# A change to a kernel

A Trainium2 kernel in raw Bass. Each change is traced through the code before it is run; then its result is given, and at the end why.

## The inputs

From the reference program:

~~~python
kernel_name = 'mk_adaln_ffn_d2_seqx_r8_12a081'
~~~

The reference program's inputs, by name, type and shape:

~~~text
x: float32 [8, 128, 512]
itok_B_2_6: int32 [8]
itok_B_0_23: int32 [8]
L0_cond_W_gate: float32 [1376, 512]
L0_cond_W_up: float32 [1376, 512]
L0_cond_W_down: float32 [512, 1376]
L0_cond_A_gate: float32 [1, 16, 16, 512]
L0_cond_B_gate: float32 [1, 16, 1376, 16]
L0_cond_A_up: float32 [1, 16, 16, 512]
L0_cond_B_up: float32 [1, 16, 1376, 16]
L0_cond_A_down: float32 [1, 16, 16, 1376]
L0_cond_B_down: float32 [1, 16, 512, 16]
L0_ffn_gate_w: float32 [1792, 512]
L0_ffn_gate_su: float32 [1792, 4]
L0_ffn_gate_sv: float32 [4, 512]
L0_ffn_up_w: float32 [1792, 512]
L0_ffn_up_su: float32 [1792, 4]
L0_ffn_up_sv: float32 [4, 512]
L0_ffn_down_w: float32 [512, 1792]
L0_ffn_down_su: float32 [512, 4]
L0_ffn_down_sv: float32 [4, 1792]
L1_cond_W: float32 [512, 512]
L1_cond_b: float32 [512]
L1_cond_lora_As: float32 [32, 512, 16]
L1_cond_lora_Bs: float32 [32, 16, 512]
L1_ffn_gate_q: int32 [1792, 512]
L1_ffn_gate_s: float32 [1792, 4]
L1_ffn_up_q: int32 [1792, 512]
L1_ffn_up_s: float32 [1792, 4]
L1_ffn_down_q: int32 [512, 1792]
L1_ffn_down_s: float32 [512, 14]
~~~

## The kernel

This version passes the check below. Parts that the changes do not touch are left out, as marked.

~~~python
from collections import namedtuple
from contextlib import ExitStack
import concourse.bass as bass
from concourse import mybir
F32 = mybir.dt.float32
F32R = mybir.dt.float32r
I32 = mybir.dt.int32
ALU = mybir.AluOpType
ACT = mybir.ActivationFunctionType
P = 128
H = 512
HK = H // P
# ... lines 13 to 17 left out
R = 16
RB = BC * R
F0 = 1376
F1 = 1792
F0_TAIL = F0 - F0 // P * P
NKD = (F0 + P - 1) // P
SR = 4
WT = 1024
ACT_TILES = 7
NT1 = F1 // P
# ... lines 28 to 32 left out
PACK = F1 + H
CUT = 6
BA = CUT * 2 * P
BB = 2 * F0 + H - BA
BP = 2 * P
NBP = NKD + H // BP
PAIRS = NB // 2
PT = TOK // PAIRS
PR = 2 * R
# ... lines 42 to 44 left out
Phase = namedtuple("Phase", "name kind layer part tiles first t0 s0 g0 d0 loads prep")
def plan_phases():
    steps = [
# ... lines 48 to 51 left out
        ("ffn0 gate/up a", "gate_up", "ffn0", 0, 7, 0, 1, "scale"),
        ("ffn0 down a", "down", "ffn0", 0, HK, 0, 1, "scale"),
        ("ffn0 gate/up b", "gate_up", "ffn0", 1, 7, 7, 1, "scale"),
        ("ffn0 down b", "down", "ffn0", 1, HK, 7, 1, "scale"),
# ... lines 56 to 59 left out
    for name, kind, layer, part, tiles, first, loads, prep in steps:
        s0 += name == "ffn0 gate/up a"
        phases.append(Phase(name, kind, layer, part, tiles, first, t0, s0, g0, d0, loads, prep))
# ... lines 63 to 69 left out
Raw = namedtuple("Raw", "slot count before")
def plan_raw(phases):
    raw, counts, holder = {}, [0, 0, 0], [None, None, None]
    for ph in phases:
        for j in range(ph.tiles):
# ... lines 75 to 82 left out
            raw[ph.name, j] = Raw(slot, counts[slot], holder[slot])
            holder[slot] = ph.t0 + j
    return raw
Scales = namedtuple("Scales", "m before done")
PAIR_FIRST = (2, 4)
def plan_scales(phases):
    scales, m, done = {}, 0, 0
    for ph in phases:
        if ph.prep != "scale":
# ... lines 92 to 102 left out
def plan_groups():
    gate_up = [("g", 0, "a"), ("g", 1, "v"), ("u", 0, "a"), ("g", 2, "v"), ("u", 1, "v"), ("u", 2, "a"), ("u", 3, "v"), ("g", 3, "v")]
    groups = []
    def add(n, name, k, by):
        last = groups[-1] if groups else None
        ea, ev = (last.ea, last.ev) if last else (0, 0)
        groups.append(Group(n, name, k, by, len(groups), ea + (by == "a"), ev + (by == "v")))
    for part in range(2):
        n = part * (ACT_TILES + HK)
        for j in range(ACT_TILES):
            for name, k, by in gate_up:
                add(n + j, name, k, by)
        n += ACT_TILES
        for o, ks in ((0, range(5)), (1, range(5)), (2, range(3)), (0, (5,)), (1, (5,)), (0, (6,)), (1, (6,)), (2, range(3, 7)), (3, range(7))):
            for k in ks:
                if (part, o) == (1, HK - 1):
                    add(n + o, "l", k, "a" if k == 0 else "v")
                else:
                    add(n + o, "d", k, "a" if k in (0, 2) else "v")
    return groups
def adaln_ffn(nc, d, out):
    phases = plan_phases()
    following = dict(zip(phases, phases[1:]))
    raw_of, scales_of = plan_raw(phases), plan_scales(phases)
    rounds = max(x.m for x in scales_of.values()) + 1
# ... lines 128 to 130 left out
    with ExitStack() as ctx:
        at = {}
        def place(name, shape, dt, offset):
            return nc.alloc_sbuf_tensor_at(name, shape, dt, offset=offset)
# ... lines 135 to 137 left out
        def sem(name):
            return ctx.enter_context(nc.semaphore(name))
        KB = 1024
        at["top"] = (nc.sbuf_base + 63) // 64 * 64
        for name, size in (("h", 32 * KB), ("xp", 16 * KB), ("act_hi", ACT_TILES * 4 * KB), ("act_lo", ACT_TILES * 4 * KB),
                           ("w", 24 * KB), ("gated", 4 * KB), ("lora0", 11 * KB + BB * PAIRS * 4),
                           ("t", 8 * KB), ("t_hi", 4 * KB), ("mask", 2 * KB), ("pack", 4 * (F1 + 3 * H)), ("lora_b1", 8 * KB), ("small", 896)):
# ... lines 145 to 162 left out
        b1_hi = place("b1_hi", [P, PAIRS, H], F32R, at["lora0"] + 4 * KB)
        b1_rows = place("b1_rows", [P, PAIRS, H], F32R, at["lora_b1"])
        b1_raw = place("b1_raw", [P, PAIRS, H], F32, at["lora_b1"])
# ... lines 166 to 179 left out
        b_down = place("b_down", [P, PAIRS, H], F32R, at["act_hi"] + 20 * KB)
# ... lines 181 to 189 left out
        last_cut = 4 * P
        last_hi, last_lo = ([place(f"last_{part}{n}", [P, size], F32R, where) for n, (size, where) in
                             enumerate(zip((last_cut, ACT_TILES * P - last_cut), places))]
                            for part, places in (("hi", (at["w"] + 10 * KB, at["w"] + 14 * KB)), ("lo", (at["lora0"] + 36 * KB, at["mask"]))))
        down_sum = place("down_sum", [P, 3, TOK], F32, at["t"])
        down_more = [place(f"down_more{n}", [P, TOK], F32, x) for n, x in enumerate((at["lora_b1"], at["lora_b1"] + 4 * KB, at["h"] + 28 * KB))]
        w_int = place("w_int", [P, 2, WT], I32, at["w"] + 16 * KB)
# ... lines 197 to 203 stand in the diff
        a_gu_hi = place("a_gu_hi", [P, HK, CH, 2, BC, R], F32R, at["act_lo"] + 16 * KB)
        a_gu_lo = place("a_gu_lo", [P, HK, CH, 2, BC, R], F32R, at["act_lo"] + 20 * KB)
        b_hi = place("b_hi", [P, 2, PAIRS, BP], F32R, at["lora_b1"])
        short_hi = place("short_hi", [P, H], F32R, at["act_lo"] + 24 * KB)
        short_part = place("short_part", [P, H], F32, at["act_lo"] + 26 * KB)
        small = at["small"]
        ids0 = place("ids0", [1, NB], I32, small)
        ids1 = place("ids1", [1, NB], I32, small + 32)
        bias = place("bias", [P, HK], F32, small + 64)
        row_id = place("row_id", [P, 4], I32, small + 96)
        silu_first = place("silu_first", [P, 1], F32, small + 192)
        sel = place("sel", [P, 12], F32, small + 128)
# ... lines 216 to 220 left out
        ps_m = ctx.enter_context(nc.psum_tensor("ps_m", [P, WT], F32))
        ps_gate, ps_up, ps_down = ([ps[:, c * CT:(c + 1) * CT] for c in range(CH)] for ps in (ps_gates, ps_ups, ps_downs))
        group_banks = [ps_gates, ps_m, ps_downs, ps_ups]
# ... lines 224 to 235 left out
        pack_zero, pack_in = sem("pack_zero"), sem("pack_in")
# ... lines 237 to 247 left out
        pack_hi_done, pack_step, pack_ready = sem("pack_hi_done"), sem("pack_step"), sem("pack_ready")
        m_ready = sem("m_ready")
        w_prod = sem("w_prod")
# ... lines 251 to 278 left out
        def chunk(c):
            return slice(c * CT, (c + 1) * CT)
        def ds(start, size):
            return bass.ds(start, size)
# ... lines 283 to 286 left out
        def k_rows(ph, k):
            return F0_TAIL if ph.name == "cond down b" and k == k_count(ph) - 1 else P
        def k_count(ph):
            return {"cond": (CUT, NKD - CUT)[ph.part], "cond1": HK}.get(ph.layer, ACT_TILES)
        def columns(ph):
            return WT if ph.kind == "gate_up" else k_count(ph) * P
# ... lines 293 to 296 left out
        def raw_weights(ph, j):
            if (ph.name, j) not in raw_of:
                return w_raw_first[:, :]
            s = raw_of[ph.name, j].slot
            return w_raw_third[:, :] if s == 2 else w_raw[:, s, :]
        def b_piece(ph, j):
            return ph.first + j
        def piece_cols(p):
# ... lines 305 to 307 left out
            return slice(start, start + (2 * F0_TAIL if p == NKD - 1 else BP))
        def by_copy(p):
            return p < len(b_copied)
        def piece_rows(p):
            return (b_rows, piece_cols(p)) if p < NKD else (b_down, slice((p - NKD) * BP, (p - NKD + 1) * BP))
        def next_piece(ph, j):
            p = {"cond gate/up a": j + 2, "cond down a": CUT + j - 1, "cond gate/up b": CUT + j + 3}[ph.name]
            first, last = (3, CUT) if ph.name == "cond gate/up a" else (CUT, NBP)
            return p if first <= p < last else None
        def pair_tokens(pair):
            return slice(pair * PT, (pair + 1) * PT)
        def quarter(n):
            return slice(n * PR, (n + 1) * PR)
        def unit_banks(ph, i, jj, c):
            if ph is phases[0] and isinstance(i, int) and 2 * i + jj == 1:
                return [ps[:, :] for ps in ps_down] if c == 0 else [ps_m[:, chunk(g)] for g in range(2)]
# ... lines 324 to 339 left out
        rest_quarters = [(last_bank(n)[:, 0:CT // 2], slice(CT + part * CT // 2, CT + (part + 1) * CT // 2))
# ... lines 341 to 353 left out
        def last_part(part):
            return slice(0, last_cut) if part == 0 else slice(last_cut, ACT_TILES * P)
# ... lines 356 to 364 left out
        def tile_steps(eng, ph, step, in_loop=True, peeled=0):
# ... lines 366 to 379 left out
        def w_prod_count(ph, i, jj):
            return scales_of[ph.name, 2 * i + jj].done
# ... lines 382 to 385 left out
        pieces = (slice(0, 4 * P), slice(4 * P, 8 * P), slice(8 * P, 14 * P))
# ... lines 387 to 413 left out
        def first_phase_weights(prepare, j, slot_free=lambda count: None):
            first = phases[0]
            if j == 1:
                slot_free(CH * 2)
                prepare(first, 1, 1)
            elif j > 2:
                slot_free(CH * j)
                prepare(*((first, (j + 1) // 2, (j + 1) % 2) if j + 1 < first.tiles else (following[first], 0, 0)))
        def load_a_gu(eng, b):
            e = eng.value_load(ids0[0:1, b:b + 1], min_val=0, max_val=d["a_gu"].shape[0] - 1)
            eng.dma_start(a_gu_raw[:, b, :], d["a_gu"][ds(e, 1)].rearrange("a p n -> (a p) n")).then_inc(a_gu_in[b // BC], 16)
        def load_b(eng, b, part, done):
            e = eng.value_load(ids0[0:1, b:b + 1], min_val=0, max_val=d["b0"].shape[0] - 1)
            row = 3 * PR + b % 2 * R
            n, start = (BA, 0) if part == 0 else (BB, BA)
            eng.dma_start(b_raw[row:row + R, b // 2, 0:n],
                          d["b0"][ds(e, 1)].rearrange("a r n -> (a r) n")[:, start:start + n]).then_inc(done, 16)
        block = ctx.enter_context(nc.Block())
        @block.sync
        def _(sp):
            def load_tile(ph, i, jj):
# ... lines 435 to 440 left out
                if ph.kind == "gate_up":
                    f = ph.first + 2 * i + jj
# ... lines 443 to 446 left out
                    sp.dma_start(w_raw[:, s, :], d["cond_gu"][ds(f, 1)].rearrange("a p n -> (a p) n")).then_inc(raw_in[s], 16)
# ... lines 448 to 454 left out
                        sp.dma_start(w_raw[0:F0_TAIL, s, main:n], d["cond_dn_tail"][o]).then_inc(raw_in[s], 16)
                elif ph.layer == "cond1":
                    sp.dma_start(w_raw[:, s, 0:n], d["cond1_w"][o]).then_inc(raw_in[s], 16)
                else:
                    sp.dma_start(w_raw[:, s, 0:n], d["ffn0_dn"][ph.part, o]).then_inc(raw_in[s], 16)
            def load_seven(ph, j):
                here = raw_of[ph.name, j]
                if here.before is not None:
                    sp.wait_ge(w_ready, here.before)
                if here.slot == 2:
                    sp.wait_ge(pack_ready, 4)
                    sp.wait_ge(down_ready, ph.d0)
                sp.dma_start(raw_weights(ph, j), d["ffn0_gu"][ph.first + j]).then_inc(raw_in[here.slot], 16)
            for n, item in enumerate(start):
                if n == 2:
                    sp.dma_start(ids0[:, :], d["ids0"]).then_inc(ids_in[0], 16)
                if item[0] == "w":
                    half = slice(item[1] * HK * P, (item[1] + 1) * HK * P)
                    sp.dma_start(w_raw[:, 0, half], d["cond_gu"][0][:, half]).then_inc(w_first_in[item[1]], 16)
                else:
                    _, c, k = item
# ... lines 476 to 483 left out
            for ph in phases:
# ... lines 485 to 501 left out
                if ph is phases[0]:
# ... lines 503 to 505 left out
                    for c in range(CH):
                        sp.wait_ge(t_hi_rows, c + 1)
                        sp.dma_start(t_rows[quarter(1), :, chunk(c)].bitcast(F32), t_rows[quarter(0), :, chunk(c)].bitcast(F32)).then_inc(t_copied[c], 16)
                        sp.wait_ge(t_lo_rows_done, c + 1)
                        sp.dma_start(t_rows[quarter(3), :, chunk(c)].bitcast(F32), t_rows[quarter(2), :, chunk(c)].bitcast(F32)).then_inc(t_copied[c], 16)
# ... lines 511 to 524 left out
                else:
                    for o in range(ph.tiles):
                        load_tile(ph, o // 2, o % 2)
                        if ph.name == "cond1" and o < 2:
                            sp.wait_ge(b1_ready, 2 * o + 2)
                            pairs_of = slice(2 * o, 2 * o + 2)
# ... lines 531 to 548 left out
            for o in (0, 1, 3):
                for c in range(CH):
# ... lines 551 to 554 left out
                    tokens = chunk(c) if (o, c) != (HK - 1, 1) else slice(CT, CT + CT // 2)
# ... lines 556 to 560 left out
        def _(pool):
# ... lines 562 to 575 left out
                pool.wait_ge(mask_ready, n + 1)
            nc.gpsimd.iota(row_id[:, 0:1], [[0, 1]], base=0, channel_multiplier=1).then_inc(rows_ready, 1)
            pool.wait_ge(start_lo, len(start))
            for b in range(NB):
                e = pool.value_load(ids0[0:1, b:b + 1], min_val=0, max_val=d["a_dn"].shape[0] - 1)
                full = (NKD - 1) * R
                pool.dma_start(a_dn_raw[:, b, 0:full], d["a_dn"][ds(e, 1)].rearrange("a p n -> (a p) n")).then_inc(a_dn_in, 16)
                pool.dma_start(a_dn_raw[0:F0_TAIL, b, full:full + R],
# ... lines 584 to 593 stand in the diff
            pool.wait_ge(ids_in[1], 16)
            def seven_sums(ph, j):
                q = tile_of(ph, j)
                raw, low = raw_weights(ph, j), w7_total[j % 2]
                pool.wait_ge(w_prod, w_prod_count(ph, 0, j))
                if j == 1:
                    pool.wait_ge(down_ready, ph.d0)
                if q == 3:
                    pool.wait_ge(w_summed, 3 * q)
                pool.wait_ge(seven_done, 7 * (q if j == 0 else q - 1))
                half = raw.rearrange("p (r h n) -> p r h n", r=2, h=2)
                nc.gpsimd.tensor_tensor(low[:, pieces[1]].rearrange("p (r n) -> p r n", r=2), half[:, :, 0],
                                        half[:, 0:1, 1].to_broadcast([P, 2, 2 * P]), ALU.add).then_inc(w_summed, 1)
                nc.gpsimd.tensor_tensor(low[:, 12 * P:14 * P], raw[:, 4 * P:6 * P], raw[:, 6 * P:8 * P], ALU.add).then_inc(w_summed, 1)
                nc.gpsimd.tensor_tensor(low[:, 8 * P:12 * P], raw[:, 0:4 * P], raw[:, 4 * P:8 * P], ALU.subtract).then_inc(w_summed, 1)
# ... lines 609 to 632 left out
            for b in range(NB):
                e = pool.value_load(ids1[0:1, b:b + 1], min_val=0, max_val=d["a1"].shape[0] - 1)
                pool.dma_start(a1_raw[:, b, :], d["a1"][ds(e, 1)].rearrange("a p n -> (a p) n")).then_inc(a1_in, 16)
                row = 3 * PR + b % 2 * R
                pool.dma_start(b1_raw[row:row + R, b // 2, :], d["b1"][ds(e, 1)].rearrange("a r n -> (a r) n")).then_inc(b1_in, 16)
            def unit_join(u):
                part, j = divmod(u, ACT_TILES)
                pool.wait_ge(dve_read, group_of[part * (ACT_TILES + HK) + j, "u", 3].ev)
                nc.gpsimd.tensor_tensor(up_sum[:, u % 3, :], up_sum[:, u % 3, :], up_more[:, u % 2, :], ALU.add).then_inc(up_done, 1)
            def unit_product(u):
                pool.wait_ge(gate_done, u + 1)
                pool.wait_ge(up_done, u + 1)
                tokens = chunk(1) if (u + 1) % ACT_TILES else slice(0, TOK)
                gate = gate_sum[:, u % 4, tokens]
                nc.gpsimd.tensor_tensor(gate, gate, up_sum[:, u % 3, tokens], ALU.mult).then_inc(half_done[1], 1)
# ... lines 648 to 651 left out
            def more_sum(part, o):
# ... lines 653 to 658 left out
                nc.gpsimd.tensor_tensor(here, here, down_more[m % 3][:, :], ALU.add).then_inc(more_added, 1)
            def rest_sum(part, o):
# ... lines 661 to 664 left out
                if m < 2 * HK - 2:
                    nc.gpsimd.tensor_tensor(here, here, down_sum[:, m % 3, :], ALU.add).then_inc(out_sum, 1)
                    return
                for c in range(CH):
                    nc.gpsimd.tensor_tensor(here[:, chunk(c)], here[:, chunk(c)], down_sum[:, m % 3, chunk(c)], ALU.add).then_inc(out_sum, 1)
# ... lines 670 to 686 left out
        def _(act):
            def integers(n):
                cols = slice(0, stored_columns(n))
                act.wait_ge(int_in[int_slot(n)], 16 * (n // 2 + 1))
                if n == 0:
                    act.wait_ge(m_ready, rounds)
                if n > 2:
                    act.wait_ge(group_ready, last_group(n - 3) + 1)
                nc.scalar.activation(w_q[:, n % 3, cols], w_int[:, int_slot(n), cols], ACT.Copy).then_inc(int_done, 1)
            def tile_hi(ph, i, jj):
                s, n = slot(ph, jj, i), slice(0, columns(ph))
                if ph.prep == "split":
                    act.wait_ge(raw_in[s], raw_count(ph, i, jj))
                else:
                    act.wait_ge(w_prod, w_prod_count(ph, i, jj))
                nc.scalar.activation(w_hi[:, s, n], w_raw[:, s, n], ACT.Copy).then_inc(w_hi_done, 1)
            def hi_of_b(p):
                cols = piece_cols(p)
                n = cols.stop - cols.start
# ... lines 706 to 712 left out
                raw = b_raw[quarter(3), :, cols]
                rows, to = piece_rows(p)
                nc.scalar.activation(b_hi[quarter(3), p % 2, :, 0:n], raw, ACT.Copy)
                last = nc.scalar.activation(rows[quarter(0), :, to], raw, ACT.Copy)
                if not by_copy(p):
                    last = nc.scalar.activation(rows[quarter(2), :, to], raw, ACT.Copy)
                last.then_inc(b_hi_done, 1)
            def hi_of_t(base, c, nets):
# ... lines 721 to 723 left out
                for g in range(nets):
                    for half in range(2):
                        for row in (0, 1) if nets == 1 else (0,):
                            last = nc.scalar.activation(t_rows[quarter(row), g, pair_tokens(2 * c + half)],
                                                        gated[quarter(2 * g + half), c, pair_tokens(half)], ACT.Copy)
                last.then_inc(t_hi_rows, 1)
            def hi_of_b1(pair):
                act.wait_ge(b1_in, 16 * NB)
                raw = b1_raw[quarter(3), pair, :]
                nc.scalar.activation(b1_hi[quarter(3), pair, :], raw, ACT.Copy)
                nc.scalar.activation(b1_rows[quarter(0), pair, :], raw, ACT.Copy).then_inc(b1_hi_done, 1)
# ... lines 735 to 738 left out
                                         a1_raw[:, c * BC:(c + 1) * BC, :].rearrange("p b (k r) -> p k b r", r=R),
                                         ACT.Copy).then_inc(a1_hi_done, 1)
            def hi_of_a_dn():
                act.wait_ge(a_dn_in, 16 * 2 * NB)
                for c in range(CH):
                    for rows, k0, k1 in ((P, 0, NKD - 1), (F0_TAIL, NKD - 1, NKD)):
                        nc.scalar.activation(a_dn[0:rows, k0:k1, c, 0:RB].rearrange("p k (b r) -> p k b r", r=R),
# ... lines 746 to 752 stand in the diff
                m = widths(ph, i, jj)
                for c in range(CH):
                    n = ph.g0 + CH * (2 * i + jj) + c
                    act.wait_ge(gate_ready, n + 1)
                    if not isinstance(i, int) or n >= CH:
                        act.wait_ge(act_ready, n - 1)
                    nc.scalar.activation(gated[0:m, c, :], unit_banks(ph, i, jj, c)[0][0:m, :], ACT.Silu).then_inc(silu_done, 1)
# ... lines 760 to 764 left out
            def gate_up_hi(ph, i, jj, c):
                m = widths(ph, i, jj)
                act.wait_ge(prod_done, ph.g0 + CH * (2 * i + jj) + c + 1)
                nc.scalar.activation(act_hi[0:m, ds(2 * i + jj, 1), chunk(c)].rearrange("p a n -> p (a n)"),
# ... lines 769 to 777 left out
            def scaled(g, out_):
                act.wait_ge(group_ready, g.m + 1)
                nc.scalar.activation(out_, group_bank(g), ACT.Copy, scale=group_scale(g)).then_inc(act_read, 1)
# ... lines 781 to 818 left out
            def x_high(n, k):
# ... lines 820 to 825 left out
                nc.scalar.activation(x_part(x_hi[n], k), x_value(n, k), ACT.Copy, scale=-1.0 if n == 7 else 1.0).then_inc(x_hi_done, 1)
# ... lines 827 to 829 left out
            def piece_hi(ph, j, piece):
                q = tile_of(ph, j)
                if piece == 0:
                    act.wait_ge(w_prod, w_prod_count(ph, 0, j))
                    if j == 0 and q > 0:
                        act.wait_ge(seven_done, 7 * q)
                    value = raw_weights(ph, j)[:, 2 * P:6 * P]
# ... lines 837 to 893 left out
            def small_t(base, scale):
                for c in range(CH):
                    act.wait_ge(t_sums, base + c + 1)
                    nc.scalar.activation(gated[0:RB, c, :], ps_m[RB:2 * RB, chunk(c)], ACT.Copy, scale=scale).then_inc(t_lo_rows, 1)
# ... lines 898 to 904 left out
            for item in start:
                if item[0] == "w":
                    half = slice(item[1] * HK * P, (item[1] + 1) * HK * P)
# ... lines 908 to 1022 left out
        def _(dve):
            chain = [0]
            def link(ins):
                chain[0] += 1
                ins.then_inc(sel_step, 1)
                dve.wait_ge(sel_step, chain[0])
            def lo(out_, value, hi):
                return nc.vector.tensor_tensor(out_, value, hi.bitcast(F32), ALU.subtract)
            def tile_product(ph, i, jj):
                raw, n = raw_weights(ph, 2 * i + jj), columns(ph)
# ... lines 1033 to 1045 stand in the diff
                dve.wait_ge(w_hi_done, ph.t0 + 2 * i + jj)
                lo(w_lo[:, s, n], w_raw[:, s, n], w_hi[:, s, n]).then_inc(w_ready, 1)
            def lo_of_b(p):
                cols = piece_cols(p)
                dve.wait_ge(b_hi_done, p + 1)
                raw, hi = b_raw[quarter(3), :, cols], b_hi[quarter(3), p % 2, :, 0:cols.stop - cols.start]
                rows, to = piece_rows(p)
                if by_copy(p):
                    lo(rows[quarter(1), :, to], raw, hi).then_inc(b_ready, 1)
                    return
                lo(rows[quarter(1), :, to], raw, hi).then_inc(b_step, 1)
                dve.wait_ge(b_step, p + 1 - sum(by_copy(n) for n in range(p)))
                lo(rows[quarter(3), :, to], raw, hi).then_inc(b_ready, 1)
            def lo_of_t(base, c, nets):
                dve.wait_ge(t_hi_done, base + c + 1)
                for g in range(nets):
                    for half in range(2):
                        rows, cols = quarter(2 * g + half), pair_tokens(half)
                        for row in (2, 3) if nets == 1 else (2,):
                            last = lo(t_rows[quarter(row), g, pair_tokens(2 * c + half)], gated[rows, c, cols], t_hi[rows, c, cols])
                last.then_inc(t_lo_rows_done, 1)
            def lo_of_b1(pair):
                dve.wait_ge(b1_hi_done, pair + 1)
                raw, hi = b1_raw[quarter(3), pair, :], b1_hi[quarter(3), pair, :]
                lo(b1_rows[quarter(1), pair, :], raw, hi).then_inc(b1_ready, 1)
# ... lines 1071 to 1075 left out
            def lo_of_a_dn():
                n = 0
                for c in range(CH):
                    for rows, k0, k1 in ((P, 0, NKD - 1), (F0_TAIL, NKD - 1, NKD)):
                        n += 1
                        dve.wait_ge(a_dn_hi_done, n)
                        hi, low = (a_dn[0:rows, k0:k1, c, x * RB:(x + 1) * RB].rearrange("p k (b r) -> p k b r", r=R) for x in range(2))
                        lo(low, a_dn_raw[0:rows, c * BC:(c + 1) * BC, k0 * R:k1 * R].rearrange("p b (k r) -> p k b r", r=R),
                           hi).then_inc(a_dn_ready, 1)
            def pack_rows():
# ... lines 1086 to 1101 stand in the diff
                dve.wait_ge(pack_step, 1)
# ... lines 1103 to 1115 stand in the diff
                    n = ph.g0 + CH * (2 * i + jj) + c
                    dve.wait_ge(silu_done, n + 1)
                    dve.wait_ge(up_ready, n + 1)
                    nc.vector.tensor_tensor(gated[0:m, c, :], gated[0:m, c, :], unit_banks(ph, i, jj, c)[1][0:m, :], ALU.mult).then_inc(prod_done, 1)
                    if not ready_together(ph, i, jj):
                        gate_up_lo(ph, i, jj, c)
                if ready_together(ph, i, jj):
                    for c in range(CH):
                        gate_up_lo(ph, i, jj, c)
            def gate_up_lo(ph, i, jj, c):
                m, j = widths(ph, i, jj), ds(2 * i + jj, 1)
# ... lines 1127 to 1129 left out
            def added(g, here):
                dve.wait_ge(group_ready, g.m + 1)
                return nc.vector.scalar_tensor_tensor(out=here, in0=group_bank(g), scalar=group_scale(g), in1=here,
                                                      op0=ALU.mult, op1=ALU.add)
            def unit_product(u):
# ... lines 1135 to 1137 left out
                nc.vector.tensor_tensor(gate, gate, up_sum[:, u % 3, chunk(0)], ALU.mult).then_inc(half_done[0], 1)
# ... lines 1139 to 1171 left out
            def last_tile(n, m):
# ... lines 1173 to 1177 left out
                for k, before, to in ((3, 2, here), (4, 1, both), (5, 3, here), (6, 4, both)):
                    dve.wait_ge(dve_read, group_of[n, "l", before].ev)
                    added(group_of[n, "l", k], to).then_inc(dve_read, 1)
                dve.wait_ge(dve_read, group_of[n, "l", 6].ev)
                nc.vector.tensor_tensor(here, here, both, ALU.add).then_inc(last_sum, 1)
                for n, (bank, tokens) in enumerate(rest_quarters):
                    dve.wait_ge(rest_ready, n + 1)
                    rest = xp[:, HK - 1, tokens]
                    nc.vector.tensor_tensor(rest, rest, bank, ALU.add).then_inc(last_sum, 1)
            def last_weights():
# ... lines 1188 to 1190 left out
                nc.vector.tensor_tensor(weights, weights, wide, ALU.mult).then_inc(last_scaled, 1)
# ... lines 1192 to 1195 left out
            def x_sum(n, k):
                c_of = {6: ((0, 0), (0, 1)), 4: ((1, 0), (0, 0)), 3: ((0, 1), (1, 1)), 1: ((0, 0), (1, 1)), 7: ((1, 0), (1, 1))}
                first, second = (x_block(half, c, k) for half, c in c_of[n])
                tiles = 2 * CH if n == 6 else CH * (2 + k) + (1 if n == 4 else CH)
                dve.wait_ge(sum_done, named["cond down b"].d0 + tiles)
                nc.vector.tensor_tensor(x_part(x_total[n], k), first, second, ALU.subtract if n in (3, 4) else ALU.add).then_inc(x_summed, 1)
            def x_low(n, k):
                dve.wait_ge(x_hi_done, x_count(n, k))
                low, value, hi = x_part(x_lo[n], k), x_value(n, k), x_part(x_hi[n], k)
                if n == 7:
                    nc.vector.scalar_tensor_tensor(out=low, in0=value, scalar=-1.0, in1=hi.bitcast(F32),
                                                   op0=ALU.mult, op1=ALU.subtract).then_inc(x_ready, 1)
                else:
                    lo(low, value, hi).then_inc(x_ready, 1)
            def piece_lo(ph, j, piece):
                q, cols = tile_of(ph, j), pieces[piece]
# ... lines 1212 to 1215 left out
                value = w7_total[j % 2][:, cols] if piece else raw_weights(ph, j)[:, 2 * P:6 * P]
                lo(w7_lo[j % 2][:, cols], value, w7_hi[j % 2][:, cols]).then_inc(w_ready if piece == 2 else piece_ready, 1)
            def block_sums(ph, j, part):
                raw, low = raw_weights(ph, j), w7_total[j % 2]
                half = raw.rearrange("p (r h n) -> p r h n", r=2, h=2)
                if part == 0:
                    nc.vector.tensor_tensor(low[:, pieces[1]].rearrange("p (r n) -> p r n", r=2), half[:, :, 0],
                                            half[:, 0:1, 1].to_broadcast([P, 2, 2 * P]), ALU.add).then_inc(w_summed, 1)
                elif part == 1:
                    nc.vector.tensor_tensor(low[:, 12 * P:14 * P], raw[:, 4 * P:6 * P], raw[:, 6 * P:8 * P], ALU.add).then_inc(w_summed, 1)
                else:
                    nc.vector.tensor_tensor(low[:, 8 * P:12 * P], raw[:, 0:4 * P], raw[:, 4 * P:8 * P], ALU.subtract).then_inc(w_summed, 1)
            def first_weights(ph):
                dve.wait_ge(first_raw_in, 16)
                dve.wait_ge(m_ready, 1)
                raw = w_raw_first[:, :]
                nc.vector.tensor_tensor(raw, raw, ps_gates[:, :], ALU.mult).then_inc(w_prod, 1)
                dve.wait_ge(w_prod, 1)
# ... lines 1234 to 1237 left out
            def seven_products(ph, j):
                dve.wait_ge(gate0_silu, tile_of(ph, j) + 1)
                dve.wait_ge(up0_done, tile_of(ph, j) + 1)
                nc.vector.tensor_tensor(up0[j % 2][:, :], up0[j % 2][:, :], gate0[j % 2][:, :], ALU.mult).then_inc(prod_done, 1)
                dve.wait_ge(gate1_silu, tile_of(ph, j) + 1)
                bank = seven_banks[j % 2][1]
                nc.vector.tensor_tensor(gate1[j % 2][:, :], gate1[j % 2][:, :], bank[:, :], ALU.mult).then_inc(prod_done, 1)
            def seven_gate1(ph, j):
# ... lines 1246 to 1252 left out
                nc.vector.tensor_tensor(gate1[j % 2][:, :], bank[:, :], more[:, :], ALU.add).then_inc(gate1_done, 1)
# ... lines 1254 to 1258 left out
            def seven_up0(ph, j):
# ... lines 1260 to 1262 left out
                nc.vector.tensor_tensor(up0[j % 2][:, :], bank[:, :], part_sum[j % 2][:, :], ALU.add).then_inc(up0_done, 1)
            def seven_tile(ph, j, nxt):
# ... lines 1265 to 1270 left out
                elif before_pair(ph, j):
                    if q != 1:
                        pair_product(ph, j + 1, 0)
# ... lines 1274 to 1277 left out
                else:
                    dve.wait_ge(down_ready, ph.d0)
                    dve.wait_ge(w_prod, 2)
# ... lines 1281 to 1285 left out
                nc.vector.tensor_tensor(e[:, :], bank_a[:, :], d[:, :], ALU.add).then_inc(part_done, 1)
                if before_pair(ph, j):
                    pair_product(ph, j + 1, 1)
                    if q == 1:
                        dve.wait_ge(w_prod, w_prod_count(ph, 0, 2))
# ... lines 1291 to 1308 left out
                if q == 0:
                    pair_product(ph, j + 2, 0)
# ... lines 1311 to 1324 left out
            def down_tile(ph, o, chunks=range(CH)):
                for c in chunks:
# ... lines 1327 to 1331 left out
                    elif ph.name == "cond1":
                        if o > 0:
                            dve.wait_ge(h_ready, h_seen(ph) + CH * (o - 1) + c + 1)
                        nc.vector.tensor_scalar(gated[:, c, :], down_bank(ph, o, c)[:, :], bias[:, o:o + 1], None, ALU.add).then_inc(sum_done, 1)
                    else:
                        nc.vector.tensor_tensor(here, here, down_bank(ph, o, c)[:, :], ALU.add).then_inc(sum_done, 1)
# ... lines 1338 to 1346 left out
            def small_t(base, scale):
                n = base - CH
                for c in range(CH):
                    dve.wait_ge(t_lo_rows, n + c + 1)
                    nc.vector.scalar_tensor_tensor(out=gated[0:RB, c, :], in0=ps_m[0:RB, chunk(c)], scalar=scale,
                                                   in1=gated[0:RB, c, :], op0=ALU.mult, op1=ALU.add).then_inc(t_added, 1)
                    dve.wait_ge(t_added, n + c + 1)
                    nc.vector.tensor_tensor(gated[0:RB, c, :], gated[0:RB, c, :], seg_mask[0:RB, :], ALU.mult).then_inc(t_masked, 1)
# ... lines 1355 to 1359 left out
            for n, item in enumerate(start):
                dve.wait_ge(start_hi, n + 1)
                if item[0] == "w":
                    half = slice(item[1] * HK * P, (item[1] + 1) * HK * P)
# ... lines 1364 to 1374 left out
            for c in range(CH):
                dve.wait_ge(t_sums, c + 1)
                nc.vector.scalar_tensor_tensor(out=gated[:, c, :], in0=ps_m[:, chunk(c)], scalar=0.5, in1=seg_mask[:, :],
                                               op0=ALU.mult, op1=ALU.mult).then_inc(t_masked, 1)
# ... lines 1379 to 1498 left out
        def _(pe):
            def sums(ps, m, s, col, ks, rhs_hi, rhs_lo, rows=lambda k: P, before=lambda k: None, start=True, stop=False):
                last = None
                for n, k in enumerate(ks):
                    before(k)
                    r = rows(k)
                    cols = slice(col + k * P, col + k * P + m)
                    nc.tensor.matmul(ps[0:m, :], w_hi[0:r, s, cols], rhs_hi(k, r), start=start and n == 0, stop=False)
                    nc.tensor.matmul(ps[0:m, :], w_hi[0:r, s, cols], rhs_lo(k, r), start=False, stop=False)
                    last = nc.tensor.matmul(ps[0:m, :], w_lo[0:r, s, cols], rhs_hi(k, r), start=False,
                                            stop=stop and n == len(ks) - 1)
                return last
            def adapters(ps, m, b, col, g, c):
                for half in range(2):
                    pair = 2 * c + half
                    last = nc.tensor.matmul(ps[0:m, pair_tokens(half)], b[:, pair, col:col + m], t_rows[:, g, pair_tokens(pair)],
                                            start=False, stop=half == 1)
                return last
            def adapter_t(c, a_cols, ks, rhs_hi, rhs_lo, rows=lambda k: P, start=True, stop=True):
                last = None
                for n, k in enumerate(ks):
                    r = rows(k)
                    nc.tensor.matmul(ps_m[:, chunk(c)], a_cols(k)[0:r, :], rhs_hi(k, r), start=start and n == 0, stop=False)
                    last = nc.tensor.matmul(ps_m[:, chunk(c)], a_cols(k)[0:r, :], rhs_lo(k, r), start=False,
# ... lines 1523 to 1552 stand in the diff
                pe.wait_ge(w_ready, ph.t0 + 2 * i + jj)
                for c in range(CH):
                    n = ph.g0 + CH * (2 * i + jj) + c
                    for g, (ps, read, ready) in enumerate(((ps_gate, silu_done, gate_ready), (ps_up, prod_done, up_ready))):
                        if not isinstance(i, int) or n >= CH:
                            pe.wait_ge(read, n - 3 if ph is phases[0] and 2 * i + jj == 2 else n - 1)
                        def input_ready(k, c=c, g=g):
                            if g == 0 and ph.name == "ffn0 gate/up a" and jj == 0 and isinstance(i, int) and i == 0:
                                pe.wait_ge(h_ready, CH * k + c + 1)
                        last = sums(ps[c], m, s, g * HK * P, range(HK), lambda k, r, c=c: h_hi[0:r, k, chunk(c)],
                                    lambda k, r, c=c: h_lo[0:r, k, chunk(c)], before=input_ready, stop=ph.layer != "cond")
                        if ph.layer == "cond":
                            last = gate_up_adapters(ps[c], m, ph, 2 * i + jj, g, c)
                        last.then_inc(ready, 1)
            def seven_free(q, n):
                before = bank_before(q)
                if (q, n) == (1, 3):
                    pe.wait_ge(gate1_done, 1)
                if n == 2 and before is not None:
                    pe.wait_ge(up0_done, before + 1)
                elif n == 3 and before is not None:
                    pe.wait_ge(prod_done, products_done(named["cond1"], 0) - CH * (2 * ACT_TILES - before - 1))
                elif n == 1 and before is not None:
                    pe.wait_ge(gate1_done, before + 1)
# ... lines 1577 to 1586 left out
            def seven_tile(ph, j):
# ... lines 1588 to 1591 left out
                for n in seven_order(q):
# ... lines 1593 to 1598 left out
                    for k in range(HK // 2):
                        if q == 0:
                            pe.wait_ge(x_ready, x_count(n, k))
                        cols = slice(seven_cols(n) + k * P, seven_cols(n) + (k + 1) * P)
                        nc.tensor.matmul(banks[n][:, :], w7_hi[s][:, cols], x_hi[n][:, k, :], start=not more and k == 0, stop=False, skip_group_check=more)
                        nc.tensor.matmul(banks[n][:, :], w7_hi[s][:, cols], x_lo[n][:, k, :], start=False, stop=False, skip_group_check=more)
                        last = nc.tensor.matmul(banks[n][:, :], w7_lo[s][:, cols], x_hi[n][:, k, :], start=False, stop=k == 1, skip_group_check=more)
                    last.then_inc(seven_done, 1)
                    if n == 1 and before_pair(ph, j):
                        pair_scales(ph, j + 1, 1)
            def gate_up_adapters(ps, m, ph, j, g, c):
# ... lines 1610 to 1614 left out
                return adapters(ps, m, b_rows, piece_cols(b_piece(ph, j)).start + g * m, g, c)
            def unit_base(ph, j, c):
                s = slot(ph, j, 0)
                for g, ps in enumerate(unit_banks(ph, 0, j, c)):
# ... lines 1619 to 1621 left out
                    last = sums(ps, P, s, g * HK * P, range(HK), lambda k, r, c=c: h_hi[:, k, chunk(c)],
                                lambda k, r, c=c: h_lo[:, k, chunk(c)], before=input_ready)
                if j == 0:
                    last.then_inc(base_done, 1)
            def first_tiles(ph):
                for c in range(CH):
                    unit_base(ph, 0, c)
                for c in range(CH):
                    pe.wait_ge(a_gu_ready, 2 * (c + 1))
                    for k in range(HK):
                        a_h, a_l = (a[:, k, c].rearrange("p g b r -> p (g b r)") for a in (a_gu_hi, a_gu_lo))
                        for n, (a, x) in enumerate(((a_h, h_hi), (a_h, h_lo), (a_l, h_hi))):
                            last = nc.tensor.matmul(ps_m[:, chunk(c)], a, x[:, k, chunk(c)], start=k == 0 and n == 0,
# ... lines 1635 to 1643 left out
            def unit_adapters(ph, j, c):
                for g, (ps, ready) in enumerate(zip(unit_banks(ph, 0, j, c), (gate_ready, up_ready))):
                    gate_up_adapters(ps, P, ph, j, g, c).then_inc(ready, 1)
# ... lines 1647 to 1657 left out
            def last_rest():
                pe.wait_ge(last_ready, 2)
                for n, (bank, tokens) in enumerate(rest_quarters):
                    if n == 1:
                        pe.wait_ge(act_read, groups[-ACT_TILES].ea)
                    for k in range(ACT_TILES):
                        part = int(k * P >= last_cut)
                        cols = slice(k * P - part * last_cut, (k + 1) * P - part * last_cut)
                        hi, low = (act[:, k, tokens] for act in (act_hi, act_lo))
                        nc.tensor.matmul(bank, last_hi[part][:, cols], hi, start=k == 0, stop=False)
                        nc.tensor.matmul(bank, last_hi[part][:, cols], low, start=False, stop=False)
                        last = nc.tensor.matmul(bank, last_lo[part][:, cols], hi, start=False, stop=k == ACT_TILES - 1)
                    last.then_inc(rest_ready, 1)
            def bank_free(g):
# ... lines 1672 to 1675 left out
                before = groups[len(groups) - ACT_TILES - len(group_banks) + g.k // 2 if g.name == "l" else g.m - len(group_banks)]
                if before.by == "a":
                    pe.wait_ge(act_read, before.ea)
                else:
                    pe.wait_ge(dve_read, before.ev)
            def down_base(ph, o, c):
# ... lines 1682 to 1690 left out
                g0 = ph.g0 - CH * k_count(ph)
                ks = range(k_count(ph))
# ... lines 1693 to 1700 left out
                return sums(down_bank(ph, o, c), P, s, 0, ks, lambda k, r: hi[0:r, k, chunk(c)],
                            lambda k, r: lo[0:r, k, chunk(c)], rows=lambda k: k_rows(ph, k), before=input_ready,
# ... lines 1703 to 1722 left out
            def t_down(ph, c):
                ks = range(k_count(ph))
                pe.wait_ge(a_dn_ready, 4)
                pe.wait_ge(act_ready, ph.g0 - CH + c + 1)
                last = adapter_t(c, lambda k: a_dn[:, ph.first + k, c, :], ks, lambda k, r: act_hi[0:r, k, chunk(c)],
                                 lambda k, r: act_lo[0:r, k, chunk(c)], rows=lambda k: k_rows(ph, k), start=ph.part == 0, stop=ph.part == 1)
# ... lines 1729 to 1731 left out
            for n in range(WARM):
                nc.tensor.matmul(ps_m[:, 0:CT], warm[:, 0:P], warm[:, :], start=n == 0, stop=n == WARM - 1)
            for ph in phases:
                def step(i, jj, nxt, ni, njj, ph=ph):
                    if nxt is not None and nxt.prep == "scale" and not has_adapters(ph) and (ph.name, 2 * i + jj) != ("ffn0 gate/up a", 0):
                        if before_pair(ph, 2 * i + jj):
                            pair_scales(ph, 2 * i + jj + 1, 0)
# ... lines 1739 to 1802 left out
def _lay_out(i):
# ... lines 1804 to 1812 left out
    cut = CUT * P
    half = F1 // 2
# ... lines 1815 to 1820 left out
    factors = np.stack([
# ... lines 1822 to 1824 left out
    s_up = i["L1_ffn_up_s"].reshape(F1 // P, P, HK).transpose(0, 2, 1)[:, UQ:]
# ... lines 1826 to 1828 left out
    arrays = {
        "x": i["x"].reshape(TOK, H).T.reshape(HK, P, TOK),
# ... lines 1831 to 1841 left out
        "factors": factors,
        "ffn0_gu": gate_up(i["L0_ffn_gate_w"], i["L0_ffn_up_w"]),
        "ffn0_dn": down(i["L0_ffn_down_w"], [(0, half), (half, F1)]),
        "cond1_w": tiles(i["L1_cond_W"], HK, P).reshape(HK, P, H),
# ... lines 1846 to 1849 left out
        "ffn1_dn": down(i["L1_ffn_down_q"], [(0, half), (half, F1)]),
        "ffn1_up_s": s_up.reshape(F1 // P, DQ_UP),
        "ffn1_dn_s": s_dn.reshape(2, HK, DQ_DOWN),
        "ffn1_group_s": s_group.reshape(F1 // P, P, GQ),
        "ffn1_down_s": i["L1_ffn_down_s"].reshape(HK, P, F1 // P).transpose(1, 0, 2).reshape(P, -1),
    }
    return {k: np.ascontiguousarray(v) for k, v in arrays.items()}
def kernel(**inputs):
# ... lines 1858 to 1867 left out
    return np.ascontiguousarray(got.reshape(H, TOK).T.reshape(NB, TOK // NB, H))
~~~

## The check

Each version is built for the chip and then run in the instruction-level simulator with its race detector on. The run must end, and the outputs must be finite and agree with the reference within bounds. A version can fail by a data race, a semaphore race, a deadlock, NaN or inf, wrong values, a read of memory that it has not written, or a refusal by the build. The simulator fills memory that was never written with NaN and refuses most reads of bytes that still belong to an earlier tile.

## Change 1, to the kernel above

~~~diff
--- before.py
+++ after.py
@@ -197,7 +197,7 @@
         w_q = place("w_q", [P, 3, WT], F32R, at["pack"])
         seg_mask = place("seg_mask", [P, CT], F32, at["mask"])
         pack_long = place("pack_long", [P, F1], F32R, at["pack"])
-        pack_short = place("pack_short", [P, 3, H], F32R, at["pack"] + 4 * F1)
+        pack_short = place("pack_short", [P, H], F32R, at["pack"] + 4 * F1)
         a_dn_raw = place("a_dn_raw", [P, NB, NKD * R], F32, at["xp"])
         pack_raw = place("pack_raw", [P, PACK], F32, at["xp"] + 4 * NB * NKD * R)
         a_gu_raw = place("a_gu_raw", [P, NB, HK * 2 * R], F32, at["act_hi"] + 20 * KB)
@@ -584,10 +584,10 @@
                                d["a_dn_tail"][ds(e, 1)].rearrange("a p n -> (a p) n")).then_inc(a_dn_in, 16)
             nc.gpsimd.memset(pack_raw[:, :], 0.0).then_inc(pack_zero, 1)
             pool.wait_ge(pack_zero, 1)
-            for q in range(3):
+            for q in range(4):
                 for v in range(4):
                     row = 32 * q + SR * v
-                    pool.dma_start(pack_raw[row:row + SR, :], d["factors"][q]).then_inc(pack_in, 16)
+                    pool.dma_start(pack_raw[row:row + SR, :], d["factors"][min(q, 2)]).then_inc(pack_in, 16)
             pool.wait_ge(up_ready, CH * CUT)
             for b in range(NB):
                 load_b(pool, b, 1, b_again_in)
@@ -746,7 +746,7 @@
                                              a_dn_raw[0:rows, c * BC:(c + 1) * BC, k0 * R:k1 * R].rearrange("p b (k r) -> p k b r", r=R),
                                              ACT.Copy).then_inc(a_dn_hi_done, 1)
             def hi_of_pack():
-                act.wait_ge(pack_in, 16 * 12)
+                act.wait_ge(pack_in, 16 * 16)
                 nc.scalar.activation(pack_long[:, :], pack_raw[:, 0:F1], ACT.Copy).then_inc(pack_hi_done, 1)
                 nc.scalar.activation(short_hi[:, :], pack_raw[:, F1:PACK], ACT.Copy).then_inc(pack_hi_done, 1)
             def gate_up_tile(ph, i, jj):
@@ -1033,13 +1033,13 @@
                 dve.wait_ge(raw_in[raw_of[ph.name, 2 * i + jj].slot], raw_count(ph, i, jj))
                 dve.wait_ge(m_ready, scales_of[ph.name, 2 * i + jj].m + 1)
                 nc.vector.tensor_tensor(raw[:, 0:n], raw[:, 0:n], ps_m[:, 0:n], ALU.mult).then_inc(w_prod, 1)
-            def pair_product(ph, first, g):
-                dve.wait_ge(m_ready, scales_of[ph.name, first].m + g + 1)
+            def pair_product(ph, first, part):
+                dve.wait_ge(m_ready, scales_of[ph.name, first].m + part + 1)
                 for n, j in enumerate((first, first + 1)):
-                    if g == 0:
+                    if part == 0:
                         dve.wait_ge(raw_in[raw_of[ph.name, j].slot], raw_count(ph, 0, j))
-                    raw = raw_weights(ph, j)[:, g * HK * P:(g + 1) * HK * P].rearrange("p (k n) -> p k n", n=P)
-                    scale = ps_m[:, :].rearrange("p (k t n) -> p k t n", t=2, n=P)[:, :, n]
+                    raw = raw_weights(ph, j).rearrange("p (g h kn) -> p g h kn", g=2, h=2)[:, :, part].rearrange("p g (k n) -> p g k n", n=P)
+                    scale = ps_m[:, :].rearrange("p (g k t n) -> p g k t n", g=2, t=2, n=P)[:, :, :, n]
                     nc.vector.tensor_tensor(raw, raw, scale, ALU.mult).then_inc(w_prod, 1)
             def tile_lo(ph, i, jj):
                 s, n = slot(ph, jj, i), slice(0, columns(ph))
@@ -1086,16 +1086,10 @@
                 dve.wait_ge(rows_ready, 1)
                 link(nc.vector.tensor_scalar(row_id[:, 1:2], row_id[:, 0:1], 2, 1, ALU.logical_shift_right, ALU.bitwise_and))
                 link(nc.vector.tensor_scalar(row_id[:, 2:3], row_id[:, 0:1], 3, 1, ALU.logical_shift_right, ALU.bitwise_and))
-                link(nc.vector.tensor_scalar(row_id[:, 3:4], row_id[:, 0:1], 5, None, ALU.logical_shift_right))
                 link(nc.vector.tensor_copy(sel[:, 0:1], row_id[:, 1:2]))
                 link(nc.vector.tensor_copy(sel[:, 2:3], row_id[:, 2:3]))
-                link(nc.vector.tensor_copy(sel[:, 10:11], row_id[:, 3:4]))
                 for a in (0, 2):
                     link(nc.vector.tensor_scalar(sel[:, a + 1:a + 2], sel[:, a:a + 1], -2.0, 1.0, ALU.mult, ALU.add))
-                for q in range(3):
-                    link(nc.vector.tensor_scalar(sel[:, 11:12], sel[:, 10:11], float(q), None, ALU.is_equal))
-                    for a in range(2):
-                        link(nc.vector.tensor_tensor(sel[:, 4 + 2 * q + a:5 + 2 * q + a], sel[:, 2 + a:3 + a], sel[:, 11:12], ALU.mult))
             def pack_long_factors():
                 dve.wait_ge(pack_hi_done, 2)
                 nc.vector.tensor_scalar(pack_raw[:, 0:F1], pack_raw[:, 0:F1], sel[:, 0:1], None, ALU.mult).then_inc(pack_step, 1)
@@ -1103,13 +1097,11 @@
                 nc.vector.scalar_tensor_tensor(out=pack_long[:, :], in0=pack_long[:, :].bitcast(F32), scalar=sel[:, 1:2],
                                                in1=pack_raw[:, 0:F1], op0=ALU.mult, op1=ALU.add).then_inc(pack_ready, 1)
             def pack_short_factors():
-                for q in range(3):
-                    a = 4 + 2 * q
-                    dve.wait_ge(pack_ready, q + 1)
-                    nc.vector.tensor_scalar(short_part[:, :], pack_raw[:, F1:PACK], sel[:, a:a + 1], None, ALU.mult).then_inc(pack_step, 1)
-                    dve.wait_ge(pack_step, q + 2)
-                    nc.vector.scalar_tensor_tensor(out=pack_short[:, q, :], in0=short_hi[:, :].bitcast(F32), scalar=sel[:, a + 1:a + 2],
-                                                   in1=short_part[:, :], op0=ALU.mult, op1=ALU.add).then_inc(pack_ready, 1)
+                dve.wait_ge(pack_ready, 1)
+                nc.vector.tensor_scalar(short_part[:, :], pack_raw[:, F1:PACK], sel[:, 2:3], None, ALU.mult).then_inc(pack_step, 1)
+                dve.wait_ge(pack_step, 2)
+                nc.vector.scalar_tensor_tensor(out=pack_short[:, :], in0=short_hi[:, :].bitcast(F32), scalar=sel[:, 3:4],
+                                               in1=short_part[:, :], op0=ALU.mult, op1=ALU.add).then_inc(pack_ready, 1)
             def gate_up_tile(ph, i, jj):
                 m = widths(ph, i, jj)
                 for c in range(CH):
@@ -1523,30 +1515,34 @@
                                             stop=stop and n == len(ks) - 1)
                 return last
             def scales(ph, i, jj, ps=ps_m):
-                before = scales_of[ph.name, 2 * i + jj].before
+                j = 2 * i + jj
+                before = scales_of[ph.name, j].before
                 if before:
                     pe.wait_ge(w_prod, before)
                 else:
-                    pe.wait_ge(pack_ready, 4)
-                last = None
+                    pe.wait_ge(pack_ready, 2)
                 if ph.kind == "gate_up":
+                    cols = slice((ph.first + j) * P, (ph.first + j + 1) * P)
+                    for k in range(HK):
+                        for g in range(2):
+                            q = g * HK + k
+                            last = nc.tensor.matmul(ps[:, q * P:(q + 1) * P], pack_short[quarter(g), k * P:(k + 1) * P],
+                                                    pack_long[quarter(g), cols], start=True, stop=True)
+                else:
+                    ks = range(k_count(ph))
+                    for k in sorted(ks, key=lambda k: (k % HK, k)):
+                        rows = quarter(2 + k // HK)
+                        last = nc.tensor.matmul(ps[:, k * P:(k + 1) * P], pack_long[rows, (ph.first + k) * P:(ph.first + k + 1) * P],
+                                                pack_short[rows, j * P:(j + 1) * P], start=True, stop=True)
+                last.then_inc(m_ready, 1)
+            def pair_scales(ph, j, part):
+                pe.wait_ge(w_prod, scales_of[ph.name, j].before + 2 * part)
+                cols = slice((ph.first + j) * P, (ph.first + j + 2) * P)
+                for k in range(2):
                     for g in range(2):
-                        for k in range(HK):
-                            q = g * HK + k
-                            last = nc.tensor.matmul(ps[:, q * P:(q + 1) * P], pack_short[:, g, k * P:(k + 1) * P],
-                                                    pack_long[:, ds((ph.first + 2 * i + jj) * P, P)], start=True, stop=True)
-                else:
-                    o = 2 * i + jj
-                    for k in range(k_count(ph)):
-                        last = nc.tensor.matmul(ps[:, k * P:(k + 1) * P], pack_long[:, (ph.first + k) * P:(ph.first + k + 1) * P],
-                                                pack_short[:, 2, o * P:(o + 1) * P], start=True, stop=True)
-                last.then_inc(m_ready, 1)
-            def pair_scales(ph, j, g):
-                pe.wait_ge(w_prod, scales_of[ph.name, j].before + 2 * g)
-                start = (ph.first + j) * P
-                for k in range(HK):
-                    last = nc.tensor.matmul(ps_m[:, k * 2 * P:(k + 1) * 2 * P], pack_short[:, g, k * P:(k + 1) * P],
-                                            pack_long[:, start:start + 2 * P], start=True, stop=True)
+                        to, row = (2 * g + k) * 2 * P, (2 * part + k) * P
+                        last = nc.tensor.matmul(ps_m[:, to:to + 2 * P], pack_short[quarter(g), row:row + P],
+                                                pack_long[quarter(g), cols], start=True, stop=True)
                 last.then_inc(m_ready, 1)
             def gate_up_tile(ph, i, jj):
                 s, m = slot(ph, jj, i), widths(ph, i, jj)
~~~

### Trace

1. The hunks in order.
 - `pack_short` shrinks from `[P, 3, H]` to `[P, H]` at the same offset, `at["pack"] + 4 * F1`.
 - Pool loads `pack_raw` for four quarters instead of three; the fourth is a second copy of `factors[2]`. `pack_in` now receives 16 DMAs.
 - `hi_of_pack` waits for `16 * 16`.
 - `pair_product` splits by `part` (halves of k) instead of by g, reading `ps_m` with a 4-D view.
 - `pack_rows` loses the `row_id[:, 3:4]`, `sel[:, 10:12]` and `sel[:, 4:10]` work.
 - `pack_short_factors` becomes one pass, with fewer `pack_step` and `pack_ready` increments.
 - PE `scales` and `pair_scales` use 32-row operands via `quarter(...)`, and `scales` waits `pack_ready` 2.

2. `pack_short` storage. The new tile takes 2 KiB where 6 KiB was used, inside the same region. It still starts right after `pack_long`, whose 4 * 1792 = 7168 bytes end there. No growth.

3. Pool loads. `row = 32 * q + SR * v` gives 0, 4, 8, 12 for q=0; 64 to 76 for q=2; 96, 100, 104, 108 for q=3. The last DMA covers rows 108:112, within 128. `factors` is stacked and the old code indexed it 0 to 2; `min(q, 2)` stays within that. Rows 16 to 31 of each quarter hold the memset zero, ordered by `pool.wait_ge(pack_zero, 1)`. `pack_in` reaches 16 * 16 = 256, exactly what ACT awaits, so the full count covers all loads.

4. Selectors. `sel[:, 0:1]` is bit 2 of the row and `sel[:, 2:3]` is bit 3. The loop `for a in (0, 2)` writes `sel[:, 1:2]` and `sel[:, 3:4]` as 1 - 2*bit. Does the short pass read a removed column? It reads 2:3 and 3:4, both written and followed by a `sel_step` wait through `link`. Formerly `sel[:, 4 + 2*q + a]` was `sel[:, 2 + a]` masked to quarter q; without the mask every quarter carries its own values, which suits 32-row operands. Row 100 has low bits 0100, as row 4 does, so quarter 3 repeats quarter 2's pattern.

5. Matmul contraction. PR = 2 * 16 = 32, so `quarter(0)` is rows 0:32 and `quarter(3)` is 96:128. In gate/up, g=0 contracts rows 0:32 and g=1 rows 32:64, the same nonzero rows the masked 128-row product used. Down uses rows 64:96 for k 0 to 3 and 96:128 for k 4 to 6, both carrying `factors[2]`. Both operands share the start partition, and the Trainium skill's TensorE page allows row tiles starting at 0/32/64/96. The values agree.

6. Do different row tiles write one PSUM bank together? The PSUM page says two TensorE writes from different row tiles of one tiling mode into one bank and quadrant at the same time collide. `ps` holds 1024 fp32, two banks of 512 columns.
 - Gate/up: `q = g * HK + k`, so g=0 writes columns 0:512 and g=1 writes 512:1024. One row tile per bank.
 - Down: sorted order for seven blocks is 0, 4, 1, 5, 2, 6, 3. Blocks 0 to 3 (tile 2) lie in bank 0, blocks 4 to 6 (tile 3) in bank 1.
 - Pair: g=0, k=0,1 gives `to` 0, 256; g=1 gives 512, 768. Again one row tile per bank.
 The next round into the bank waits on `w_prod` at the printed sites. Every matmul has `start=True` and a single contraction, so cleared bits harm no open sum. The single increment on the last matmul is sound because the TensorE page has matmuls end in program order.

7. `pair_product` indexing. Raw column for (g, part, k, n) is g*512 + part*256 + k*128 + n, which is weight block 2*part + k of net g. Scale column is g*512 + k*256 + t*128 + n with t = n-th tile of the pair. `pair_scales` writes columns `(2 * g + k) * 256` with 256 columns covering tiles j and j+1, from short block `(2 * part + k) * P`. First trip part 0, g 0, k 0: block 0. Last trip part 1, g 1, k 1: short block 3 at `to` 768. They match. Shapes are [128, 2, 2, 128] on both sides. Increments of `w_prod` stay two per part, matching `before + 2 * part`.

8. The semaphore counts of the pack. `pack_long_factors` increments `pack_step` to 1 and `pack_ready` to 1. The short pass waits `pack_ready` 1, increments `pack_step` to 2, waits 2, and increments `pack_ready` to 2. Formerly three short passes carried `pack_ready` to 4. PE's `pe.wait_ge(pack_ready, 2)` follows the new total. Does every other waiter follow it? In the sync block `load_seven` reads:
 `if here.slot == 2:` / `sp.wait_ge(pack_ready, 4)` / `sp.wait_ge(down_ready, ph.d0)`.
 The diff has no hunk there, so this wait for 4 remains.

9. Can anything else supply the missing two? The printed increments of `pack_ready` are only the long one and the short one. In the old version their sum, 1 + 3 = 4, exactly met PE's old wait of 4. A call repeated in an omitted part would have made the old chained waits `pack_ready, q + 1` and `pack_step, q + 2` pass early; nothing printed suggests one.

10. Is the branch taken? `plan_raw` keeps three counters, `[0, 0, 0]`, and `raw_weights` maps `s == 2` to `w_raw_third`. The branch in `load_seven` is specific to `ffn0_gu` tiles in slot 2. The assignment lines and the call site are left out, but a third raw slot with its own guard shows the plan uses it. At the first such tile SP stops at value 2 against 4, and all later SP loads stop with it; DVE then waits on `raw_in`, PE on `w_prod`/`w_ready`, and the outputs are never finished.

11. Weighing. Addressing, banks, selectors and PE waits close. The stale `sp.wait_ge(pack_ready, 4)` against a total of 2 is certain on every schedule once a slot 2 tile is loaded, and comes before any output comparison. The forecast is a hang in the sync queue; the remaining doubt is the omitted slot assignment and any omitted increment.

Verdict before the run: it deadlocks (chance of passing: 6 in 100).

### Result

The version deadlocked.

~~~text
DeadlockException: Deadlock detected!
simulate(): machine quiescent with 42 timeline(s) still parked — deadlock:
  core 0 I-1610: parked on SemWait { wait: SyncWait { sync_type: semaphore, id: 174, ant_name: Some("seven_done"), wait_mode: sem_ge_imm, wait_value: Some(11), wait_reg: None }, receive_overhead_ns: 8 }
  core 0 I-2622: parked on SemWait { wait: SyncWait { sync_type: semaphore, id: 102, ant_name: Some("raw_in2"), wait_mode: sem_ge_imm, wait_value: Some(16), wait_reg: None }, receive_overhead_ns: 7 }
[cut]
~~~

## Trying a fix

Steps 8 to 10 of the trace found this: `load_seven` still has `sp.wait_ge(pack_ready, 4)` while the total is now 2. The second printed line, a wait for `raw_in2` to reach 16, fits the slot 2 load that SP never issues; the `seven_done` wait for 11 likely follows from it. The rest is cut.

~~~diff
--- before.py
+++ after.py
@@ -463,5 +463,5 @@
                     sp.wait_ge(w_ready, here.before)
                 if here.slot == 2:
-                    sp.wait_ge(pack_ready, 4)
+                    sp.wait_ge(pack_ready, 2)
                     sp.wait_ge(down_ready, ph.d0)
                 sp.dma_start(raw_weights(ph, j), d["ffn0_gu"][ph.first + j]).then_inc(raw_in[here.slot], 16)
~~~

The long pass and the single short pass bring `pack_ready` to 2, so SP can pass and load slot 2. At 2 both passes have ended, so the reads of `pack_raw` and `short_part` that the old 4 covered stay covered. The risk is a second fault behind the hang: an omitted wait on the old total, or a race between the new row tiles or the regrouped pair products. The printed bank and count arithmetic closes, which outweighs it. Chance of passing: 85 in 100.

The patched version passed the check.

The run confirms that the stale wait was the whole fault this check could see; it was not made on a chip. With 2, SP waits for both pack passes, as 4 did for all four before, so the patch cures the fault, adds no order beyond that and keeps the whole change. That the `seven_done` wait follows from the missing load was a guess at left-out lines; it is gone in the passing run.

## Why change 1 failed

The rule comes from the code: a `wait_ge` above the total of all increments is never met. Before the change the long pass and the three short passes brought `pack_ready` to 4, which met this wait in `load_seven` as well as PE's. A chip would hang too, since the Trainium skill's page on debugging hangs lists unsatisfiable semaphore waits as a usual cause; not run on a chip.

The trace in hindsight. The forecast was right, and by the real cause. Step 8 decided it: it compared the new total of 2 with the printed waiters on `pack_ready` and found the stale 4 in `load_seven`. Step 10 rested on the left-out slot assignment of `plan_raw` and on the left-out call site; the `raw_in2` wait for 16 bears out that slot 2 is used. Step 9's doubt about an unseen increment is settled by the two runs together: they differ only in this wait, and the version that waits for 4 deadlocks while the patched version passes, so the total does not reach 4 while SP stands at that wait. Step 10's "DVE then waits on `raw_in`" fits I-2622, though the message names no engine; its PE waits on `w_prod`/`w_ready` are not in the printed part. The new row tiles and views that steps 5 to 7 closed also stand in the patched version.

To carry over. When a change reduces how often a semaphore is incremented, recount the new total and compare it with every wait on that name on every engine's queue, including helpers that the diff does not touch.
